# Two graph-transformer layers with attention and expert feed-forward blocks on 384 rows

A Trainium2 kernel in raw Bass, and a series of changes to it. Each change is traced through the code, then its result is given.

The kernel carries 384 rows of width 1024 in `xr`, as three blocks of 128 partitions, through two layers that hold attention, graph aggregation and eight-expert feed-forward parts. The sync engine streams weights into `ring`, eight slots of 1024 columns that the first expert layer reuses as `ringf`, while the tensor engine multiplies into the eight PSUM banks. The scalar engine evicts banks and evaluates `Exp`, `Ln`, `Sigmoid` and `Relu`, and the vector engine does normalisation, masks, routing and residual sums. The gpsimd engine gathers the rows of each expert through offsets in `idx`, with conditional overflow rounds for experts that receive more than 128 rows. Every order between engines is an explicit semaphore count, and dependent instructions on the vector, scalar and gpsimd engines go through `step`, which waits for each result, or behind another semaphore wait.

## The inputs

The reference program's inputs, by name, type and shape:

~~~text
x: float32 [384, 1024]
src: int32 [12288]
dst: int32 [12288]
edge_type_5: int32 [12288]
L0_gnn_edge_type_weights: float32 [4]
L0_gnn_wq: float32 [1024, 1024]
L0_gnn_bq: float32 [1024]
L0_gnn_wk: float32 [1024, 1024]
L0_gnn_bk: float32 [1024]
L0_gnn_wv: float32 [1024, 1024]
L0_gnn_bv: float32 [1024]
L0_gnn_wiq: float32 [1024, 1024]
L0_gnn_biq: float32 [1024]
L0_gnn_wik: float32 [1024, 1024]
L0_gnn_bik: float32 [1024]
L0_gnn_wiv: float32 [1024, 1024]
L0_gnn_biv: float32 [1024]
L0_gnn_wo: float32 [1024, 1024]
L0_gnn_bo: float32 [1024]
L0_mix_beta: float32 [16]
L0_mix_Wq: float32 [1024, 1024]
L0_mix_bq: float32 [1024]
L0_mix_Wk: float32 [1024, 1024]
L0_mix_bk: float32 [1024]
L0_mix_Wv: float32 [1024, 1024]
L0_mix_bv: float32 [1024]
L0_mix_Wo: float32 [1024, 1024]
L0_mix_bo: float32 [1024]
L0_ffn_wqkv: float32 [24, 1024]
L0_ffn_w1: float32 [8, 704, 1024]
L0_ffn_w2: float32 [8, 1024, 352]
L1_gnn_W: float32 [1024, 1024]
L1_gnn_a: float32 [1, 2048]
L1_mix_W_Q: float32 [1024, 1024]
L1_mix_W_K: float32 [1024, 1024]
L1_mix_W_V: float32 [1024, 1024]
L1_mix_W_fc: float32 [1024, 1024]
L1_mix_gamma: float32 [1024]
L1_mix_beta: float32 [1024]
L1_ffn_centroids: float32 [8, 1024]
L1_ffn_w1: float32 [8, 1024, 512]
L1_ffn_b1: float32 [8, 512]
L1_ffn_w2: float32 [8, 512, 1024]
L1_ffn_b2: float32 [8, 1024]
L1_ffn_gamma: float32 [8, 1024]
L1_ffn_beta: float32 [8, 1024]
~~~

## The kernel

This version passes the check below. Parts that the changes do not touch are left out, as marked.

~~~python
from contextlib import ExitStack
import numpy as np
import concourse.bass as bass
from concourse import mybir
F32 = mybir.dt.float32
F16 = mybir.dt.float16
BF16 = mybir.dt.bfloat16
I32 = mybir.dt.int32
U32 = mybir.dt.uint32
ALU = mybir.AluOpType
ACT = mybir.ActivationFunctionType
AX = mybir.AxisListType
P = 128
N = 384
NB = N // P
D = 1024
KB = D // P
HEADS = 16
DH = D // HEADS
EDGES = 12288
ET = EDGES // P
GT_ = 8
EG = ET // GT_
F0 = 352
NE = 8
F1 = 512
FB1 = F1 // P
SLOTS = 8
EPS = 1e-5
NEG = -1e30
CH_A = 0
CH_B = CH_A + 48
CH_O = CH_B + 24
CH_L1 = CH_O + 16
CH_F1 = CH_L1 + 40
CHUNKS = CH_F1 + 64
UPW = 2 * 2 * F0
CAP = 128
LAST = F0 - 2 * P
ROUNDS = NB - 1
C_BIAS = 0
C_BIV = 64
C_BETA = 72
C_B1 = 80
C_GAM = 112
C_BET = 176
C_EW = 240
NCOLS = 244
T_A = 8
T_B = T_A + 48
T_O = T_B + 16
T_LN2 = T_O + 8
T_LN3 = T_LN2 + 8
T_Q = T_LN3 + 8
T_MIX = T_Q + 8
T_FE = T_MIX + 8
EW, GL, G2, ZE, EL, AF = range(1, 7)
MIXED, ALBC, AFF, GTURN = range(1, 5)
DIAG, CETS, GATE, GDONE = range(1, 5)
# ... lines 60 to 88 left out
    def __init__(self, eng, sem):
        self.eng, self.sem, self.n, self.off = eng, sem, 0, 0
    def __call__(self, ins):
        self.n += 1
        ins.then_inc(self.sem, 1)
        self.eng.wait_ge(self.sem, self.off + self.n)
    def enter(self, turn, per):
        self.mark, self.per, self.off = self.n, per, turn * per
    def leave(self, turns):
        assert self.n - self.mark == self.per, (self.n, self.mark)
        self.n, self.off = self.mark + self.per * turns, 0
def program(nc, x, stream, c32, c16, cols_d, edges_d, up0_d, dn0_d, wqkv_d, cent_d,
            bo_g, bo_m, a_lr, gam_d, bet_d, b2_d,
            xs, ys, yo, out):
    with ExitStack() as ctx:
        def sb(name, shape, dt=F32):
            return ctx.enter_context(nc.sbuf_tensor(name, shape, dt))
        def sem(name):
            return ctx.enter_context(nc.semaphore(name))
# ... lines 108 to 111 left out
        Y = sb("Y", [P, 6, KB * N])
        G = sb("G", [P, 9216])
        mask = sb("mask", [P, NB, N])
        CT = sb("CT", [P, NB, N])
# ... lines 116 to 150 left out
        bank = [ctx.enter_context(nc.psum_tensor(f"bank{i}", [P, 512], F32)) for i in range(8)]
# ... lines 152 to 163 left out
        def YT(s):
            return Y[:, s, :].rearrange("p (k n) -> p k n", k=KB)
        def YN(s):
            return Y[:, s, :].rearrange("p (b d) -> p b d", b=NB)
# ... lines 168 to 248 left out
        M = Y[:, 1, 0:2 * NB * N].rearrange("p (h b n) -> p h b n", h=2, b=NB)
        S = G[:, 0:4 * NB * N].rearrange("p (u b n) -> p u b n", u=4, b=NB)
        PT = G[:, 4608:4608 + NB * N].rearrange("p (b n) -> p b n", b=NB)
# ... lines 252 to 266 left out
        CET = G[:, 1040:1040 + NB * N].rearrange("p (b n) -> p b n", b=NB)
        eT = G[:, 2304:2304 + NB * N].rearrange("p (b n) -> p b n", b=NB)
        dg = G[:, 3456:3456 + NB * P].rearrange("p (b n) -> p b n", b=NB)
        den = G[:, 3840:3840 + 2 * NB].rearrange("p (b j) -> p b j", b=NB)
        rden = G[:, 3850:3850 + 2 * NB].rearrange("p (b j) -> p b j", b=NB)
        rsm = G[:, 3860:3860 + NB]
        rsi = G[:, 3864:3864 + NB]
        a_l = Y[:, 5, 0:1024]
        a_r = Y[:, 5, 1024:2048]
        prod = Y[:, 5, 2048:3072]
        b2 = Y[0:NE, 5, 2048:3072]
        block = ctx.enter_context(nc.Block())
        @block.sync
        def _(sp):
            for b in range(NB):
                sp.dma_start(xr[:, b, :], x[b * P:(b + 1) * P, :]).then_inc(x_in, 16)
            def load(r, c):
                sp.dma_start(ring[:, r, :], stream[c]).then_inc(landed[r], 16)
            for r in range(SLOTS):
                load(r, r)
            with sp.Fori(1, CH_L1 // 8) as g:
                for r in range(SLOTS):
                    sp.wait_ge(chunk_used, 8 * g - 7 + r)
                    load(r, 8 * g + r)
            def load_up(e, j):
                sp.dma_start(ringf[:, j * UPW:(j + 1) * UPW], up0_d[e, j]).then_inc(up_in[j], 16)
            def load_dn(e):
                sp.dma_start(ringf[:, 6144:8192].rearrange("p (k n) -> p k n", k=2),
                             dn0_d[e, 0:2 * P, :].rearrange("(k p) n -> p k n", p=P)).then_inc(dn_in, 16)
                sp.dma_start(dnb, dn0_d[e, 2 * P:F0, :]).then_inc(dn_in, 16)
            for j in range(4):
                sp.wait_ge(chunk_used, CH_L1 - 8 + ((j + 1) * UPW - 1) // 1024 + 1)
                load_up(0, j)
            sp.wait_ge(chunk_used, CH_L1)
            load_dn(0)
            with sp.Fori(1, NE) as e:
                for j in range(4):
                    sp.wait_ge(M0.up_used, 4 * e - 3 + j)
                    load_up(e, j)
                sp.wait_ge(M0.dn_used, e)
                load_dn(e)
            sp.wait_ge(M0.up_used, 4 * NE)
            for r in range(6):
                load(r, CH_L1 + r)
            sp.wait_ge(M0.dn_used, NE)
            for r in range(6, 8):
                load(r, CH_L1 + r)
            with sp.Fori(CH_L1 // 8 + 1, CH_F1 // 8 + 1) as g:
                for r in range(SLOTS):
                    sp.wait_ge(chunk_used, 8 * g - 7 + r)
                    load(r, 8 * g + r)
            with sp.Fori(1, NE) as e:
                for r in range(SLOTS):
                    sp.wait_ge(M1s.up_used if r < 4 else M1s.dn_used, 4 * e - 3 + r % 4)
                    load(r, 8 * e + CH_F1 + r)
            for b in range(NB):
                sp.wait_ge(y_ready, b + 1)
                sp.dma_start(out[b * P:(b + 1) * P, :], xr[:, b, :]).then_inc(stored, 16)
            sp.wait_ge(stored, 16 * NB)
        @block.gpsimd
        def _(pool):
            step = Chain(pool, gstep)
            pool.wait_ge(rows_in, 32)
            step(pool.tensor_tensor(rows[:, 0, :], rows[:, 0, :], rows[:, 1, :], ALU.add))
            pool.wait_ge(xn_ready, NB)
            for b in range(NB):
                pool.tensor_tensor(xr[:, b, :], xr[:, b, :], rows[:, 0, :], ALU.add).then_inc(bias_added, 1)
            pool.wait_ge(bias_added, NB)
            pool.dma_start(rows[:, 0, :], gam_d.to_broadcast([P, D])).then_inc(rows2_in, 16)
            pool.dma_start(rows[:, 1, :], bet_d.to_broadcast([P, D])).then_inc(rows2_in, 16)
            for p in range(2):
                pool.wait_ge(t_evicted, T_B + 8 + p + 1)
                if p == 0:
                    pool.wait_ge(mask_ready, 1)
                pool.tensor_copy(qs[:, p, :], YT(0)[:, p, :])
                pool.tensor_copy(ks[:, p, :], YT(1)[:, p, :]).then_inc(staged, 1)
            pool.wait_ge(t_evicted, T_O)
            with pool.Fori(1, 4) as i:
                for p in range(2):
                    pool.wait_ge(scores_ready, 12 * i - 12 + 6 * p + 6)
                    pool.tensor_copy(qs[:, p, :], Y[:, 0, bass.ds((2 * i + p) * N, N)])
                    pool.tensor_copy(ks[:, p, :], Y[:, 1, bass.ds((2 * i + p) * N, N)]).then_inc(staged, 1)
            def gather(dst, src, col, done):
                pool.indirect_dma_start(dst, None, src, bass.IndirectOffsetOnAxis(ap=idx[:, col:col + 1], axis=0))\
                    .then_inc(done, 16)
            def experts(R, S, between):
                for e in range(NE):
                    pool.wait_ge(R.rows_known, 1 if e == 0 else 2)
                    if e == 0:
                        pool.wait_ge(xs_stored, 48 if S is M0 else 96)
                    else:
                        pool.wait_ge(S.xt_ready, 2 * e)
                    gather(Xg, xs, e, S.gathered)
                    if e == 0:
                        between()
            def give_back(R, S, choices):
                pool.wait_ge(R.dest_known, 1)
                pool.wait_ge(S.y_stored, 16 * NE)
                for b in range(NB):
                    for c in range(choices):
                        gather(back[:, c * NB + b, :], ys, 8 + c * NB + b, back_in[b])
            def overflow(R, S, kind, choices):
                for v in range(ROUNDS * NE):
# ... lines 370 to 372 left out
                    if kind == 0:
# ... lines 374 to 378 left out
                        pool.dma_start(dnb_over, dn0_d[e, 2 * P:F0, :]).then_inc(S.weights, 16)
                    else:
                        for r in range(SLOTS):
                            pool.dma_start(G[:, r * 1024:(r + 1) * 1024], stream[CH_F1 + 8 * e + r])\
                                .then_inc(S.weights, 16)
                    gather(Xg, xs, 16 + v, S.gathered)
# ... lines 385 to 388 left out
            def branch(R, layer):
                pool.wait_ge(R.flagged, 1)
                return pool.value_load(flag[0:1, layer:layer + 1])
            experts(R0, M0, lambda: None)
            over0 = branch(R0, 0)
            give_back(R0, M0, 2)
            with pool.If(over0 > 0):
                overflow(R0, O0, 0, 2)
# ... lines 397 to 400 left out
            def add_feats():
                pool.wait_ge(xh_ready, NB)
                for b in range(NB):
                    pool.tensor_tensor(xr[:, b, :], xr[:, b, :], xn[:, b, :], ALU.add).then_inc(feats_added, 1)
# ... lines 405 to 410 left out
        def _(act):
# ... lines 412 to 420 left out
            def seed(c):
                act.wait_ge(var_ready, c + 1)
                step(act.activation(lnv[:], ve[:], ACT.Ln))
                act.activation(rs0[:], lnv[:], ACT.Exp, scale=-0.5).then_inc(rstd_seed, 1)
# ... lines 425 to 438 left out
            seed(0)
            act.wait_ge(act_input, EW)
            act.activation(spw[:, 1, :], spw[:, 3, :], ACT.Ln).then_inc(act_output, 1)
            evict_transposes(0, 0, xnT)
# ... lines 443 to 482 left out
            def evict_N(base, dst, func, done):
                for half in range(2):
                    act.wait_ge(chunk_used, base + 4 * half + 4)
                    for b in range(NB):
                        act.activation(dst[:, b, half * 512:(half + 1) * 512],
                                       bank[2 + 3 * half + b][:], func).then_inc(done, 1)
            evict_N(CH_B + 16, YN(3), ACT.Copy, v2_done)
            def exps(h, u):
                for b in range(NB):
                    act.wait_ge(scores_read, 3 * h + b + 1)
                    act.activation(S[:, u, b, :], S[:, u, b, :], ACT.Exp, scale=-1.0, bias=nmx[:, u, b:b + 1],
                                   accum_out=rsum[:, u, b:b + 1]).then_inc(exp_done, 1)
            def turn_out(h, first=False):
                for mb in range(2):
                    act.wait_ge(pt_ready, 3 * h + mb + 1)
                    if mb == 0 and not first:
                        act.wait_ge(av_ready, h)
                    act.activation(PT[:, mb, :], bank[5 + mb][:, 0:N], ACT.Copy).then_inc(pt01, 1)
# ... lines 501 to 518 left out
            evict_transposes(T_LN2, 16, xnT)
            act.wait_ge(act_input, GL)
            act.activation(w[:, 200:392], w[:, 200:392], ACT.Exp).then_inc(act_output, 1)
            act.wait_ge(act_input, G2)
            act.activation(w[:, 0:3], w[:, 0:3], ACT.Exp).then_inc(act_output, 1)
            def store_rows(src):
                for b in range(NB):
                    act.dma_start(xs[b * P:(b + 1) * P, :], src[:, b, :]).then_inc(xs_stored, 16)
# ... lines 527 to 539 left out
            def act_hidden(S, v, kind, e):
                if kind == 0:
                    act.wait_ge(S.up_used, 4 * v + 4)
                    act.activation(sg, bank[2][:, 0:F0], ACT.Sigmoid).then_inc(S.sig_done, 1)
                else:
                    relu_T(S, v, e)
            def relu_T(S, v, e):
                act.wait_ge(S.ht_ready, v + 1)
                for f in range(FB1):
                    last = act.activation(hT[:, f, :], bank[4][:, f * P:(f + 1) * P], ACT.Relu,
                                          bias=cols[:, bass.ds(4 * e + C_B1 + f, 1)])
                last.then_inc(S.ht_done, 1)
            def output(S, v, kind, rows_out, free):
                act.wait_ge(S.dn_used, v + 1 if kind == 0 else 4 * v + 4)
                if free:
                    act.wait_ge(S.y_stored, 16 * v)
# ... lines 556 to 595 left out
            for m in range(KB):
                act.wait_ge(chunk_used, CH_L1 + 8 + m + 1)
                act.activation(YT(1)[:, m, :], bank[m % 2][:, 0:N], ACT.Sigmoid).then_inc(t_evicted, 1)
            act.wait_ge(act_input, ZE)
            act.activation(eT[:], eT[:], ACT.Exp).then_inc(act_output, 1)
            evict_N(CH_L1 + 16, YN(2), ACT.Sigmoid, k_done)
            act.wait_ge(act_input, EL)
            act.activation(Y[:, 5, :], Y[:, 5, :], ACT.Exp).then_inc(act_output, 1)
            evict_N(CH_L1 + 24, YN(3), ACT.Copy, v_done)
# ... lines 605 to 609 left out
            seed(5)
            act.wait_ge(act_input, AF)
            act.activation(w[:, 24:48], w[:, 216:240], ACT.Sigmoid).then_inc(act_output, 1)
            act.wait_ge(xh_ready, NB)
# ... lines 614 to 617 left out
        def _(pe):
# ... lines 619 to 626 left out
            def chunk_T(r, rhs, free, arrived, to):
                pe.wait_ge(landed[r], arrived)
                pe.wait_ge(t_evicted, free)
                for k in range(KB):
                    last = pe.matmul(bank[to][:, 0:N], ring[:, r, k * P:(k + 1) * P], rhs(k),
                                     start=(k == 0), stop=(k == KB - 1))
                last.then_inc(chunk_used, 1)
# ... lines 634 to 641 left out
            def layer_N(g, lhs, arrived, wait_half):
                for half in range(2):
                    wait_half(half)
                    for kk in range(4):
                        r = 4 * half + kk
                        chunk_N(r, lhs, 2 * kk, half, arrived(r), kk == 0, kk == 3)
            def tok(area):
                v = YT(area)
                return lambda k, b: v[:, k, b * P:(b + 1) * P]
            def xtok(k, b):
                return xnT[:, k, b * P:(b + 1) * P]
# ... lines 653 to 666 left out
            def layer_A(layer, before=None):
                keys(layer)
                for m in range(KB):
                    if before:
                        before(m)
                    chunk_T(m, lambda k: xnT[:, k, :], layer * 8 + m + T_A - 1, layer * 16 + 16, m % 2)
            with pe.Fori(0, 5) as layer:
                layer_A(layer)
            def head_sums(m):
                if m == 0:
                    pe.wait_ge(mixprod, 1)
                if m >= 2:
                    pe.wait_ge(mixs_taken, m - 1)
                pe.matmul(bank[2 + m % 2][:, 0:N], bd, YT(0)[:, m, :], start=True, stop=True).then_inc(mixs_ready, 1)
# ... lines 681 to 710 left out
            def free_b(half):
                if half == 0:
                    pe.wait_ge(codes_taken, 3 * EG + 3)
                else:
                    pe.wait_ge(ct_done, NB)
# ... lines 716 to 792 left out
            def route(R):
                A = w[:, 168:192].rearrange("p (b e) -> p b e", b=NB)
                pe.wait_ge(R.assigned, 1)
                for b in range(NB):
                    for a in range(b + 1):
                        pe.matmul(bank[2][:, 96 + b * 8:96 + b * 8 + 8], later if a == b else ones, A[:, a, :],
                                  start=(a == 0), stop=(a == b))
                for a in range(NB):
                    last = pe.matmul(bank[2][:, 120:128], ones, A[:, a, :], start=(a == 0), stop=(a == NB - 1))
                last.then_inc(R.ranked, 1)
                for e in range(NE):
                    pe.wait_ge(R.slots, e + 1)
                    for b in range(NB):
                        last = pe.matmul(bank[3 if e == 0 else 4][:, e:e + 1], slot[:, b, e, :], token[:, b:b + 1],
                                         start=(b == 0), stop=(b == NB - 1))
                    if e == 0 or e == NE - 1:
                        last.then_inc(R.listed, 1)
# ... lines 810 to 816 left out
            def up(S, v, kind, W, arrived):
                pe.wait_ge(S.xt_done, 2 * v + 2)
                for j in range(4):
                    arrived(j)
                    for k in range(2):
# ... lines 822 to 827 left out
                        else:
                            o = j * 1024 + k * 512
                            last = pe.matmul(bank[2][:], x_, W[:, o:o + 512], **se)
                    last.then_inc(S.up_used, 1)
            def turn_hidden(S, v, kind):
                pe.wait_ge(S.h_ready, v + 1)
                for f in range(3 if kind == 0 else 4):
                    n = LAST if kind == 0 and f == 2 else P
                    last = pe.transpose(bank[4][0:n, f * P:(f + 1) * P], hid[:, f * P:f * P + n], ident)
                last.then_inc(S.ht_ready, 1)
            def down(S, v, kind, W, Wb, arrived, free):
# ... lines 839 to 842 left out
                if kind == 0:
                    for half in range(2):
                        for f in range(3):
# ... lines 846 to 848 left out
                            last = pe.matmul(bank[5 + half][:], h_, w_, start=(f == 0), stop=(f == 2))
                    last.then_inc(S.dn_used, 1)
            pe.wait_ge(t_evicted, T_LN2 + 8)
            route(R0)
            def up_arrived0(e):
                return lambda j: pe.wait_ge(up_in[j], 16 * e + 16)
            def dn_arrived0(e):
                return lambda j: pe.wait_ge(dn_in, 32 * e + 32)
# ... lines 857 to 898 left out
            def down1(S, v, W, arrived, free):
# ... lines 900 to 902 left out
                for kk in range(2):
                    for half in range(2):
# ... lines 905 to 907 left out
                        for k in range(2):
                            last = pe.matmul(bank[5 + half][:], hT[:, 2 * kk + k, :],
                                             W[:, r * 1024 + k * 512:r * 1024 + (k + 1) * 512],
                                             start=(kk == 0 and k == 0), stop=(kk == 1 and k == 1),
                                             skip_group_check=True)
                        last.then_inc(S.dn_used, 1)
            pe_overflow(R0, O0, 0, 0)
            def arr(g):
                return lambda r: 16 * (CH_L1 // 8 + g + 1)
# ... lines 917 to 942 left out
            K, V = YN(2), YN(3)
# ... lines 944 to 987 left out
            def ring1(e):
                return lambda r: pe.wait_ge(landed[r], 16 * e + 16 * (CH_F1 // 8 + 1))
            turn_rows(M1s, 0)
            pe.wait_ge(b2_added, 6)
# ... lines 992 to 1009 left out
        def _(v):
            step = Chain(v, dstep)
            tt, ts, stt = v.tensor_tensor, v.tensor_scalar, v.scalar_tensor_tensor
            def rstds(c, src, waits=None):
                for b in range(NB):
                    if waits:
                        waits(b)
                    v.bn_stats(st[:, b, 0:6], src[:, b, 0:512])
                    step(v.bn_stats(st[:, b, 6:12], src[:, b, 512:1024]))
                    last = v.bn_aggr(mv[:, b, :], st[:, b, :])
                step(last)
                ts(ve[:], mv[:, :, 1], EPS, None, ALU.add).then_inc(var_ready, 1)
                v.wait_ge(var_ready, c + 1)
                v.wait_ge(rstd_seed, c + 1)
                step(tt(nwt[:], rs0[:], rs0[:], ALU.mult))
                step(tt(nwt[:], nwt[:], ve[:], ALU.mult))
                step(ts(nwt[:], nwt[:], -0.5, 1.5, ALU.mult, ALU.add))
                step(tt(rstd[:], rs0[:], nwt[:], ALU.mult))
            def normalise(dst, src, done):
                for b in range(NB):
                    ts(dst[:, b, :], src[:, b, :], mv[:, b, 0:1], rstd[:, b:b + 1],
                       ALU.subtract, ALU.mult).then_inc(done, 1)
# ... lines 1032 to 1041 left out
            step(tt(codef[:], codef[:], wts[:], ALU.add))
            stt(codef[:], codef[:], 3.0, digit, ALU.add, ALU.mult).then_inc(edges_ready, 2)
            v.wait_ge(edges_ready, 2)
            v.wait_ge(x_in, 16 * NB)
            rstds(0, xr)
            normalise(xn, xr, xn_ready)
            v.wait_ge(beta_exp, 2)
            ts(spw[:, 3, :], spw[:, 2, :], 1.0, None, ALU.add).then_inc(act_input, 1)
            step(ts(scale[:, 0:8], scale[:, 0:8], 0.125, None, ALU.mult))
            step(v.tensor_copy(scale[:, 8:16], scale[:, 0:8]))
# ... lines 1052 to 1054 left out
            tt(sbias[:], cols[:, C_BIAS:C_BIAS + 64], scale[:], ALU.mult).then_inc(cols_ready, 1)
            v.wait_ge(act_input, EW)
            v.wait_ge(act_output, EW)
            step(stt(spw[:, 3, :], spw[:, 3, :], -1.0, spw[:, 2, :], ALU.add, ALU.subtract))
            step(tt(spw[:, 1, :], spw[:, 1, :], spw[:, 3, :], ALU.subtract))
            step(stt(spw[:, 0, :], spw[:, 0, :], 0.0, spw[:, 1, :], ALU.max, ALU.add))
            def dedup(group, q):
                v.wait_ge(keys_ready, group + 1)
                v.wait_ge(edges_ready, group + 2)
                for t in range(GT_):
                    e = group * 8 + t
                    src = bank[4 + 2 * q + t // 4][:, (t % 4) * P:(t % 4 + 1) * P]
                    last = stt(junk[:, t, :], src, keyf[:, bass.ds(e, 1)], later, ALU.is_equal, ALU.mult,
                               accum_out=ndup[:, bass.ds(e, 1)])
                last.then_inc(edges_ready, 1)
            def dedups(layer):
                for q in range(2):
                    dedup(layer * 2 + q, q)
            dedups(0)
            with v.Fori(0, 2) as s:
                step.enter(s, 3)
                v.wait_ge(t_evicted, 8 * s + T_A + 8)
                z = Y[:, bass.ds(s, 1), :].rearrange("p a n -> p (a n)")
                stt(tmp[0], z, -1.0, z, ALU.mult, ALU.min).then_inc(sp_neg, 1)
                dedups(s + 1)
                v.wait_ge(sp_exp, s + 1)
                ts(tmp[0], tmp[1], 1.0, None, ALU.add).then_inc(sp_one, 1)
                v.wait_ge(sp_one, s + 1)
                v.wait_ge(sp_ln, s + 1)
                step(stt(tmp[0], tmp[0], -1.0, tmp[1], ALU.add, ALU.subtract))
                step(tt(tmp[2], tmp[2], tmp[0], ALU.subtract))
                step(stt(z, z, 0.0, tmp[2], ALU.max, ALU.add))
                step.leave(2)
            tt(Y[:, 0, :], Y[:, 0, :], Y[:, 1, :], ALU.mult).then_inc(mixprod, 1)
            with v.Fori(3, 6) as layer:
                dedups(layer)
            v.wait_ge(edges_ready, 2 + EG)
            step(stt(wts[:], ndup[:], 0.0, codef[:], ALU.is_equal, ALU.mult))
            v.wait_ge(mixprod, 1)
            v.memset(M[:], 0.0).then_inc(codes_taken, 3)
# ... lines 1095 to 1101 left out
            def onehots(g, q, first=False):
                if not first:
                    v.wait_ge(group_done, g - 1)
                for t in range(GT_):
                    e = g * 8 + t
                    v.tensor_scalar(onehot[:, q, t, 1, :], iota, srcf[:, bass.ds(e, 1)], wts[:, bass.ds(e, 1)],
                                    ALU.is_equal, ALU.mult)
                    v.tensor_scalar(onehot[:, q, t, 0, :], iota, srcf[:, bass.ds(e, 1)], None, ALU.is_equal)
                    v.tensor_scalar(onehot[:, q, t, 2, :], iota, dstf[:, bass.ds(e, 1)], None,
                                    ALU.is_equal).then_inc(oh_ready, 1)
            def take(g, half):
                v.wait_ge(codes_ready, g + 1)
                v.wait_ge(codes_taken, 3 * g + 3)
                for b in range(NB):
                    tt(M[:, half, b, :], bank[2 + b][:, 0:N], M[:, half, b, :], ALU.max).then_inc(codes_taken, 1)
            v.wait_ge(mixs_taken, 8)
            onehots(0, 0, True)
            onehots(1, 1, True)
            take(0, 0)
            take(1, 0)
            with v.Fori(1, EG // 4) as i:
                for q in range(2):
                    onehots(2 * i + q, q)
                take(2 * i, 0)
                take(2 * i + 1, 0)
            with v.Fori(EG // 4, EG // 2) as i:
                for q in range(2):
                    onehots(2 * i + q, q)
                take(2 * i, 1)
                take(2 * i + 1, 1)
            W9 = NB * N
            code = G[:, 0:W9]
            diag = G[:, W9:2 * W9]
            here = G[:, 2 * W9:3 * W9]
            kind_ = G[:, 3 * W9:4 * W9]
            pick = G[:, 4 * W9:5 * W9]
            mk = mask[:].rearrange("p b n -> p (b n)")
            M1 = Y[:, 1, 0:W9]
            M2 = Y[:, 1, W9:2 * W9]
            v.wait_ge(group_done, EG)
            v.wait_ge(codes_taken, 3 * EG + 3)
            step(stt(code, M2, 0.0, M1, ALU.is_equal, ALU.mult))
            tt(code, code, M2, ALU.add).then_inc(m_taken, 1)
            step(v.memset(diag, 0.0))
            for b in range(NB):
                last = v.tensor_copy(diag[:, b * N + b * P:b * N + (b + 1) * P], ident)
            step(last)
            v.wait_ge(m_taken, 1)
            step(stt(diag, code, 0.0, diag, ALU.is_equal, ALU.mult))
            step(ts(kind_.bitcast(I32), code.bitcast(I32), 21, 3, ALU.logical_shift_right, ALU.bitwise_and))
            step(v.tensor_copy(pick, kind_.bitcast(I32)))
            step(stt(kind_, diag, 3.0, pick, ALU.mult, ALU.add))
            step(stt(here, code, 0.0, diag, ALU.is_gt, ALU.add))
            for c in range(4):
                wc = spw[:, 0, c:c + 1]
                if c == 0:
                    step(ts(mk, kind_, 0.0, wc, ALU.is_equal, ALU.mult))
                else:
                    step(ts(pick, kind_, float(c), wc, ALU.is_equal, ALU.mult))
                    step(tt(mk, mk, pick, ALU.add))
            step(tt(mk, mk, here, ALU.mult))
            step(ts(here, here, -1.0, -NEG, ALU.add, ALU.mult))
            tt(mk, mk, here, ALU.add).then_inc(mask_ready, 1)
            v.wait_ge(mask_ready, 1)
            def read_scores(h, u, ahead):
                for b in range(NB):
                    v.wait_ge(scores_ready, 3 * h + b + 1)
                    if b == 0 and ahead:
                        v.wait_ge(pt_ready, 3 * h - 9)
                    v.memset(tick[:, 3 * u + b:3 * u + b + 1], 0.0)
                    v.tensor_tensor_reduce(out=S[:, u, b, :], in0=bank[2 + b][:, 0:N], in1=mask[:, b, :], scale=-1.0,
                                           scalar=3e38, op0=ALU.add, op1=ALU.min,
                                           accum_out=nmx[:, u, b:b + 1]).then_inc(scores_read, 1)
            def turn_out(h, first=False):
                v.wait_ge(pt_ready, 3 * h + 3)
                if not first:
                    v.wait_ge(av_ready, h)
                v.tensor_copy(PT[:, 2, :], bank[7][:, 0:N]).then_inc(pt2, 1)
            def take_av(h, u):
                v.wait_ge(exp_done, 3 * h + 3)
                step(v.reciprocal(rinv[:, u, :], rsum[:, u, :]))
                v.wait_ge(av_ready, h + 1)
                dst = xn[:, :, bass.ds(h * DH, DH)]
                tt(dst, bank[u % 2][:, 0:NB * DH].rearrange("p (b d) -> p b d", b=NB),
                   rinv[:, u, :].unsqueeze(2).to_broadcast([P, NB, DH]), ALU.mult).then_inc(av_taken, 1)
            v.wait_ge(t_evicted, T_A)
            read_scores(0, 0, False)
            read_scores(1, 1, False)
            for u in range(4):
                turn_out(u, u == 0)
                read_scores(u + 2, (u + 2) % 4, u >= 2)
                take_av(u, u)
            with v.Fori(1, 3) as i:
                step.enter(i - 1, 4)
                for u in range(4):
# ... lines 1197 to 1213 left out
            normalise(xn, xr, xn_ready)
            def small(a, n):
                return w[:, a:a + n]
            mx24 = small(400, 72)
            pr = small(200, 192)
            pr4 = pr.rearrange("p (b e j) -> p b e j", b=NB, e=NE)
            pr3 = pr.rearrange("p (b j) -> p b j", j=NE)
            m24 = small(480, 24)
            s24 = small(504, 24)
            l24 = small(528, 24)
            lg = small(24, 24)
            lg3 = lg.rearrange("p (b e) -> p b e", b=NB)
            gat = small(72, 24)
            gat3 = gat.rearrange("p (b e) -> p b e", b=NB)
            m1, m2, i1, dlt = small(3, 3), small(6, 3), small(9, 3), small(0, 3)
            eq = small(96, 24)
            eq3 = eq.rearrange("p (b e) -> p b e", b=NB)
            oh1 = small(120, 24).rearrange("p (b e) -> p b e", b=NB)
            oh2 = small(144, 24).rearrange("p (b e) -> p b e", b=NB)
            def bc(t, n=NE):
                return t.unsqueeze(2).to_broadcast([P, NB, n])
            def first_max(l3, mx, dst, i1=i1):
                step(v.tensor_reduce(mx, l3, AX.X, ALU.max))
                step(tt(eq3, l3, bc(mx), ALU.is_equal))
                step(stt(eq, eq, -100.0, k32[:, 514:538], ALU.mult, ALU.add))
                step(v.tensor_reduce(i1, eq3, AX.X, ALU.min))
                step(ts(i1, i1, 100.0, None, ALU.add))
                step(tt(dst, iota8, bc(i1), ALU.is_equal))
# ... lines 1242 to 1246 left out
            def b3(t):
                return t.rearrange("p (b e) -> p b e", b=NB)
            def one_hot_slots(e, where):
                for b in range(NB):
                    last = ts(slot[:, b, e, :], iota[:, 0:CAP], where[:, b * 8 + e:b * 8 + e + 1], None, ALU.is_equal)
                return last
            def route(R):
                v.wait_ge(R.ranked, 1)
                v.tensor_reduce(cmax, bank[2][:, 120:128], AX.X, ALU.max)
                step(v.tensor_copy(rank, bank[2][:, 96:120]))
                step(stt(posm, rank, 1.0, small(168, 24), ALU.add, ALU.mult))
                step(ts(posm, posm, -1.0, None, ALU.add))
                for e in range(NE):
                    one_hot_slots(e, posm).then_inc(R.slots, 1)
                    if e == 0:
                        v.wait_ge(R.listed, 1)
                        v.tensor_copy(idx[:, 0:1], bank[3][:, 0:1]).then_inc(R.rows_known, 1)
                v.wait_ge(R.listed, 2)
                v.tensor_copy(idx[:, 1:8], bank[4][:, 1:8]).then_inc(R.rows_known, 1)
                step(ts(cmax, cmax, float(CAP), None, ALU.is_gt))
                col_ = 0 if R is R0 else 1
                v.tensor_copy(flag[:, col_:col_ + 1], cmax).then_inc(R.flagged, 1)
            def rows_back(oh, rows_, c, score, out_):
                step(tt(b3(ohk), oh, b3(inr), ALU.mult))
                step(tt(t24, ohk, rows_, ALU.mult))
                step(v.tensor_reduce(kept[:, 3 * c:3 * c + 3], b3(ohk), AX.X, ALU.add))
                step(v.tensor_reduce(dest[:, 3 * c:3 * c + 3], b3(t24), AX.X, ALU.add))
                step(tt(out_[:, 3 * c:3 * c + 3], kept[:, 3 * c:3 * c + 3], score, ALU.mult))
            def scores(R, ohs, ss):
# ... lines 1276 to 1279 left out
                n = NB * len(ohs)
                v.tensor_copy(idx[:, 8:8 + n], dest[:, 0:n]).then_inc(R.dest_known, 1)
            def v_hidden(S, v_, kind, chain):
                if kind == 0:
# ... lines 1284 to 1289 left out
                else:
                    v.wait_ge(S.up_used, 4 * v_ + 4)
                    v.tensor_copy(hid, bank[2][:]).then_inc(S.h_ready, 1)
            def v_experts(S, kind):
# ... lines 1294 to 1299 left out
            def v_overflow(R, S, kind, layer, choices):
# ... lines 1301 to 1303 left out
                with v.If(over > 0):
                    for r in range(ROUNDS):
# ... lines 1306 to 1311 left out
                        v.wait_ge(R.over_listed, r + 1)
                        v.tensor_copy(idx[:, 16 + 8 * r:24 + 8 * r], bank[3 + r][:, 0:8]).then_inc(R.over_known, 1)
                    chain(ts(posr, rank, 2.0 * CAP, float((NE - 1) * CAP), ALU.is_ge, ALU.mult))
                    chain(stt(rowid, rowid, -float(CAP), posr, ALU.add, ALU.add))
# ... lines 1316 to 1322 left out
                    n = NB * choices
                    v.tensor_copy(idx[:, 32:32 + n], dest[:, 0:n]).then_inc(R.over_known, 1)
                    v.memset(tick[:, 0:1], 0.0).then_inc(S.turn, 1)
                    with v.Fori(0, ROUNDS) as r:
# ... lines 1327 to 1336 left out
                    for m in range(n):
                        b = m % NB
                        v.wait_ge(S.back, 16 * m + 16)
                        v.wait_ge(S.turn, ROUNDS * NE + m + 1)
                        stt(xr[:, b, :], Xg, sco[:, m:m + 1], xr[:, b, :], ALU.mult, ALU.add).then_inc(S.turn, 1)
                    v.wait_ge(S.turn, ROUNDS * NE + n + 1)
            v.wait_ge(pe_output, MIXED)
# ... lines 1344 to 1349 left out
            step(v.tensor_reduce(m24, pr3, AX.X, ALU.max))
            tt(pr3, pr3, m24.unsqueeze(2).to_broadcast([P, 24, NE]), ALU.subtract).then_inc(act_input, 1)
            v.wait_ge(act_output, GL)
            step(v.tensor_reduce(s24, pr3, AX.X, ALU.add))
# ... lines 1354 to 1362 left out
            tt(A3, oh1, oh2, ALU.add).then_inc(R0.assigned, 1)
            tt(dlt, m2, m1, ALU.subtract).then_inc(act_input, 1)
            route(R0)
            v.wait_ge(act_output, G2)
# ... lines 1367 to 1372 left out
            for b in range(NB):
                v.wait_ge(back_in[b], 32)
                for c in range(2):
                    ins = stt(xr[:, b, :], back[:, c * NB + b, :], sc[:, c * NB + b:c * NB + b + 1], xr[:, b, :],
                              ALU.mult, ALU.add)
                    if c == 0:
# ... lines 1379 to 1390 left out
            for b in range(NB):
                last = ts(dg[:, b, :], ident, al[:, b:b + 1], None, ALU.mult)
            last.then_inc(pe_input, 1)
            v.wait_ge(pe_output, ALBC)
            for b in range(NB):
                last = ts(CET[:, b, :], bank[0][:, 0:N], ar[:, b:b + 1], -1.0, ALU.add, ALU.mult)
            step(last)
            stt(eT[:], CET[:], 0.1, CET[:], ALU.mult, ALU.min).then_inc(act_input, 1)
            v.wait_ge(act_output, ZE)
            tt(CET[:], CT[:], eT[:], ALU.mult).then_inc(pe_input, 1)
# ... lines 1401 to 1404 left out
            v.wait_ge(agg_ready, 1)
            step(ts(rsm, bank[1][:, 0:NB], 1e-5, None, ALU.add))
            step(v.reciprocal(rsi, rsm))
            t_ = YN(4)
            for b in range(NB):
                v.wait_ge(agg_ready, b + 1)
                ts(t_[:, b, 0:512], bank[2 + b][:], rsi[:, b:b + 1], None, ALU.mult)
                ts(t_[:, b, 512:1024], bank[5 + b][:], rsi[:, b:b + 1], None, ALU.mult).then_inc(agg_taken, 1)
            v.wait_ge(agg_taken, NB)
            ts(Y[:, 5, :], Y[:, 4, :], 0.0, None, ALU.min).then_inc(act_input, 1)
            v.wait_ge(act_output, EL)
            xf = xr[:].rearrange("p b d -> p (b d)")
            step(stt(xf, Y[:, 4, :], 0.0, xf, ALU.max, ALU.add))
            step(stt(xf, Y[:, 5, :], -1.0, xf, ALU.add, ALU.add))
            for a in range(8):
                v.wait_ge(kv_ready, a + 1)
                tt(kvbd[:, a, :], bank[a % 2][:, 0:130], bdx, ALU.mult).then_inc(kv_taken, 1)
            for a in range(8):
                v.wait_ge(num_ready, a + 1)
                if a:
                    v.wait_ge(num_taken, a)
                nd = bank[a % 2][:, 0:390].rearrange("p (b c) -> p b c", b=NB)
                step(ts(den[:], nd[:, :, 128:130], 1e-8, None, ALU.add))
                step(v.reciprocal(rden[:], den[:]))
                for j in range(2):
                    last = tt(YN(2)[:, :, a * P + j * DH:a * P + (j + 1) * DH], nd[:, :, j * DH:(j + 1) * DH],
                              rden[:, :, j:j + 1].to_broadcast([P, NB, DH]), ALU.mult)
                last.then_inc(num_taken, 1)
            for half in range(2):
                v.wait_ge(chunk_used, CH_L1 + 32 + 4 * half + 4)
                for b in range(NB):
                    sl = slice(half * 512, (half + 1) * 512)
                    tt(YN(3)[:, b, sl], bank[2 + 3 * half + b][:], xn[:, b, sl], ALU.add).then_inc(zf_done, 1)
            rstds(3, YN(3), lambda b: v.wait_ge(zf_done, 4 + b))
            z3 = YN(3)
            for b in range(NB):
                step(stt(z3[:, b, :], z3[:, b, :], mv[:, b, 0:1], rows[:, 0, :], ALU.subtract, ALU.mult))
                step(stt(xr[:, b, :], z3[:, b, :], rstd[:, b:b + 1], xr[:, b, :], ALU.mult, ALU.add))
            rstds(4, xr)
            normalise(xn, xr, xn_ready)
            v.wait_ge(xn_ready, 4 * NB)
            rstds(5, xn)
            normalise(YN(2), xn, xh_ready)
            v.wait_ge(pe_output, AFF)
            v.tensor_copy(small(216, 24), bank[2][:, 0:24]).then_inc(act_input, 1)
            v.wait_ge(act_input, AF)
            aff = small(216, 24).rearrange("p (b e) -> p b e", b=NB)
            first_max(aff, small(204, 3), oh1)
            v.tensor_copy(A3, oh1).then_inc(R1.assigned, 1)
            route(R1)
            v.wait_ge(act_output, AF)
            tt(gat, small(120, 24), small(24, 24), ALU.mult).then_inc(pe_input, 1)
            v.wait_ge(pe_input, GATE)
            step(v.tensor_reduce(m1, gat3, AX.X, ALU.add))
            scores(R1, [oh1], [m1])
            v.wait_ge(pe_output, GTURN)
            v.tensor_copy(GTr[:], bank[7][0:NE, 0:N]).then_inc(pe_input, 1)
            v.wait_ge(feats_added, NB)
            for n in range(6):
                half, b = n // NB, n % NB
                v.wait_ge(b2_ready, n + 1)
                d = xr[:, b, half * 512:(half + 1) * 512]
                tt(d, d, bank[2 + n][:], ALU.add).then_inc(b2_added, 1)
            v_experts(M1s, 1)
            v.wait_ge(b2_added, 6)
            v_overflow(R1, O1, 1, 1, 1)
            for b in range(NB):
                v.wait_ge(back_in[b], 48)
                stt(xr[:, b, :], back[:, b, :], sc[:, b:b + 1], xr[:, b, :], ALU.mult, ALU.add).then_inc(y_ready, 1)
def t_chunks(a):
    m = a.shape[1] // P
    return np.ascontiguousarray(a.reshape(KB, P, m, P).transpose(2, 1, 0, 3)).reshape(m, P, 1024)
def n_chunks(a):
    k = a.shape[0] // 256
    return np.ascontiguousarray(a.reshape(k, 2, P, 2, 512).transpose(0, 3, 2, 1, 4)).reshape(k, 2, P, 1024)
def halves(*mats):
    cs = [n_chunks(a) for a in mats]
    return [c[:, h] for h in range(2) for c in cs]
def weight_stream(I):
    parts = [t_chunks(I[n].T) for n in ("L0_mix_Wq", "L0_mix_Wk", "L0_mix_Wv", "L0_gnn_wq", "L0_gnn_wk", "L0_gnn_wv",
# ... lines 1485 to 1496 left out
def constants():
# ... lines 1498 to 1503 left out
    iota8 = np.tile(np.arange(NE, dtype=f) + 100, (P, NB))
    digit = np.tile(np.ldexp(f(1), 3 * (np.arange(ET) % 48) - 72).astype(f), (P, 1))
    ebase = np.tile(np.arange(NE, dtype=f) * CAP, (P, NB))
    c32 = np.concatenate([ident, bd, headcol, later, np.ones((P, P), f), iota8, digit, ebase], 1)
    token = np.arange(N).reshape(NB, P).T
    c16 = np.concatenate([np.tile(np.arange(N), (P, 1)), ident, ident * N, token], 1).astype(np.float16)
    return c32, c16
def kernel(**inputs):
    import concourse.bacc as bacc
    from concourse.bass_utils import run_bass_kernel_spmd as run
    I = {k: np.asarray(a) for k, a in inputs.items()}
    c32, c16 = constants()
    def col(a, m=KB):
        return a.reshape(m, P).T
    cols = np.concatenate(
        [col(I[n]) for n in ("L0_mix_bq", "L0_mix_bk", "L0_mix_bv", "L0_gnn_bq", "L0_gnn_bk", "L0_gnn_bv",
                             "L0_gnn_biq", "L0_gnn_bik", "L0_gnn_biv")]
        + [col(np.repeat(I["L0_mix_beta"], DH)), col(I["L1_ffn_b1"], 32), col(I["L1_ffn_gamma"], 64),
           col(I["L1_ffn_beta"], 64), np.tile(I["L0_gnn_edge_type_weights"], (P, 1))], 1)
# ... lines 1523 to 1536 left out
    args = [nc.dram_tensor("in_" + k, a.shape, mybir.dt.from_np(a.dtype), kind="ExternalInput").ap()
            for k, a in arrays.items()]
    for name, n in (("xs", N), ("ys", NE * CAP), ("yo", ROUNDS * NE * CAP)):
        args.append(nc.dram_tensor(name, (n, D), F32, kind="Internal").ap())
    out = nc.dram_tensor("out", (N, D), F32, kind="ExternalOutput").ap()
# ... lines 1542 to 1545 left out
~~~

## The check

Each version is built for the chip and then run in the instruction-level simulator with its race detector on. The run must end, and the outputs must be finite and agree with the reference within bounds. A version can fail by a data race (a PSUM bank conflict among them), a semaphore race, a deadlock, NaN or inf, wrong values, a read of memory that it has not written, or a refusal by the build. The simulator fills memory that was never written with NaN and refuses most reads of bytes that still belong to an earlier tile.

## Change 1, to the kernel above

~~~diff
--- before.py
+++ after.py
@@ -1133,7 +1133,7 @@
             code = G[:, 0:W9]
             diag = G[:, W9:2 * W9]
             here = G[:, 2 * W9:3 * W9]
-            kind_ = G[:, 3 * W9:4 * W9]
+            idx = G[:, 3 * W9:4 * W9]
             pick = G[:, 4 * W9:5 * W9]
             mk = mask[:].rearrange("p b n -> p (b n)")
             M1 = Y[:, 1, 0:W9]
@@ -1148,16 +1148,16 @@
             step(last)
             v.wait_ge(m_taken, 1)
             step(stt(diag, code, 0.0, diag, ALU.is_equal, ALU.mult))
-            step(ts(kind_.bitcast(I32), code.bitcast(I32), 21, 3, ALU.logical_shift_right, ALU.bitwise_and))
-            step(v.tensor_copy(pick, kind_.bitcast(I32)))
-            step(stt(kind_, diag, 3.0, pick, ALU.mult, ALU.add))
+            step(ts(idx.bitcast(I32), code.bitcast(I32), 21, 3, ALU.logical_shift_right, ALU.bitwise_and))
+            step(v.tensor_copy(pick, idx.bitcast(I32)))
+            step(stt(idx, diag, 3.0, pick, ALU.mult, ALU.add))
             step(stt(here, code, 0.0, diag, ALU.is_gt, ALU.add))
             for c in range(4):
                 wc = spw[:, 0, c:c + 1]
                 if c == 0:
-                    step(ts(mk, kind_, 0.0, wc, ALU.is_equal, ALU.mult))
+                    step(ts(mk, idx, 0.0, wc, ALU.is_equal, ALU.mult))
                 else:
-                    step(ts(pick, kind_, float(c), wc, ALU.is_equal, ALU.mult))
+                    step(ts(pick, idx, float(c), wc, ALU.is_equal, ALU.mult))
                     step(tt(mk, mk, pick, ALU.add))
             step(tt(mk, mk, here, ALU.mult))
             step(ts(here, here, -1.0, -NEG, ALU.add, ALU.mult))
~~~

The change renames the vector block's local `kind_`, a slice of `G` used in building the mask, to `idx`. Two things are to be checked: whether every `idx` in `route`, `scores` and `v_overflow` denotes the buffer from which `gather` takes its row offsets, and whether the shift, copy and comparisons that fill `mk` all use the same slice of `G`.

`route`, `scores` and `v_overflow` are nested inside the vector block's `_(v)`. Python binds a name assigned anywhere in a function to that function, and nested functions reading the name take that binding. `W9` is 3 × 384 = 1152, so `idx = G[:, 3 * W9:4 * W9]` makes their `idx` columns 3456–4607 of `G`. `gather` stands in the gpsimd block, so its `idx[:, col:col + 1]` still names the offset buffer. The mask code is consistent: the shift, the copy, `stt` and the four comparisons all use the same slice, so `mk` is unchanged.

In `route(R0)`, `v.tensor_copy(idx[:, 0:1], bank[3][:, 0:1])` therefore writes `G` column 3456, yet still increments `R.rows_known`. The gpsimd engine passes `rows_known` 1 and `xs_stored` 48, and `gather(Xg, xs, e, S.gathered)` with `e` = 0 reads column 0 of the offset buffer, whose filling copy went to `G`. Columns 1–7, and 8–13 in `give_back`, have the same gap. Column 0 is met first because `experts` starts at `e` = 0, and its offsets were never written.

Verdict: it reads memory that it has not written, or goes out of bounds.

Result: the version read memory that it had not written, or went out of bounds.

~~~text
RuntimeError: Attempt to read data for sbuf tensor idx (id: 33) accessed memory that's uninitialized
~~~

## Change 2, to the kernel above

~~~diff
--- before.py
+++ after.py
@@ -299,12 +299,17 @@
                 load_up(0, j)
             sp.wait_ge(chunk_used, CH_L1)
             load_dn(0)
-            with sp.Fori(1, NE) as e:
+            def next_up(e):
                 for j in range(4):
                     sp.wait_ge(M0.up_used, 4 * e - 3 + j)
                     load_up(e, j)
-                sp.wait_ge(M0.dn_used, e)
-                load_dn(e)
+            next_up(1)
+            with sp.Fori(2, NE) as e:
+                next_up(e)
+                sp.wait_ge(M0.dn_used, e - 1)
+                load_dn(e - 1)
+            sp.wait_ge(M0.dn_used, NE - 1)
+            load_dn(NE - 1)
             sp.wait_ge(M0.up_used, 4 * NE)
             for r in range(6):
                 load(r, CH_L1 + r)
@@ -315,10 +320,19 @@
                 for r in range(SLOTS):
                     sp.wait_ge(chunk_used, 8 * g - 7 + r)
                     load(r, 8 * g + r)
-            with sp.Fori(1, NE) as e:
-                for r in range(SLOTS):
-                    sp.wait_ge(M1s.up_used if r < 4 else M1s.dn_used, 4 * e - 3 + r % 4)
+            def next_w1(e):
+                for r in range(4):
+                    sp.wait_ge(M1s.up_used, 4 * e - 3 + r)
                     load(r, 8 * e + CH_F1 + r)
+            def next_w2(e):
+                for r in range(4, 8):
+                    sp.wait_ge(M1s.dn_used, 4 * e - 7 + r)
+                    load(r, 8 * e + CH_F1 + r)
+            next_w1(1)
+            with sp.Fori(2, NE) as e:
+                next_w1(e)
+                next_w2(e - 1)
+            next_w2(NE - 1)
             for b in range(NB):
                 sp.wait_ge(y_ready, b + 1)
                 sp.dma_start(out[b * P:(b + 1) * P, :], xr[:, b, :]).then_inc(stored, 16)
~~~

The change reorders the sync engine's weight loads in both expert layers, so that expert `e`'s first-matrix loads precede expert `e - 1`'s second-matrix loads. Two things are to be checked: whether the tensor engine can reach each `up_used` count without second-matrix weights still queued behind that wait, and whether each `dn_used` threshold ensures that the region being reloaded has had its last read.

`up` increments `up_used` four times per expert. In trip `e`, `next_up(e)` waits for counts 4e-3 to 4e, the up products of expert e-1, whose weights were issued one step earlier. The down products of e-1 use hidden rows made from those up products, so they stand behind them on the tensor queue. Only down products through e-2 can stand in front, and their weights are issued: `load_dn(0)` before the loop, `load_dn(e - 2)` in the trip before. In layer 1, expert 0's eight chunks come with `g` = 16 and `next_w2(e - 2)` precedes `next_w1(e)`, so the same counts are reachable.

`M0.dn_used` rises once per expert, on the last down matmul. Count e-1 therefore closes expert e-2, the previous user of columns 6144–8191 and `dnb`, before `load_dn(e - 1)`. The Trainium skill's page "TensorE: Matmul & The Clock Gate" says matmuls complete in program order, so that increment covers the earlier reads. In `next_w2`, 4e-7+r equals the kernel's 4e-3+r%4 for r = 4 to 7. Each load keeps its own threshold.

Verdict: it passes the check.

Result: the version passed the check.

## Change 3, to the kernel above

~~~diff
--- before.py
+++ after.py
@@ -299,12 +299,17 @@
                 load_up(0, j)
             sp.wait_ge(chunk_used, CH_L1)
             load_dn(0)
-            with sp.Fori(1, NE) as e:
+            def next_up(e):
                 for j in range(4):
                     sp.wait_ge(M0.up_used, 4 * e - 3 + j)
                     load_up(e, j)
-                sp.wait_ge(M0.dn_used, e)
-                load_dn(e)
+            next_up(1)
+            with sp.Fori(2, NE) as e:
+                next_up(e)
+                sp.wait_ge(M0.dn_used, e - 1)
+                load_dn(e - 1)
+            sp.wait_ge(M0.dn_used, NE - 1)
+            load_dn(NE - 1)
             sp.wait_ge(M0.up_used, 4 * NE)
             for r in range(6):
                 load(r, CH_L1 + r)
~~~

The change reorders the first expert layer's loads on the sync engine, so that `next_up(e)` precedes `load_dn(e - 1)`, with the first and last steps outside the loop. Two things are to be checked: whether each `load_dn` follows the last read of the previous expert's weights in `ringf` and `dnb`, and whether `M0.up_used` can reach each awaited count without down weights not yet issued.

`load_dn` writes `ringf` columns 6144–8191 and `dnb`. `down` with kind 0 puts one increment of `S.dn_used` on the last matmul of an expert, after both halves, and the Trainium skill's page "TensorE: Matmul & The Clock Gate" says matmuls complete in program order. Count e-1 therefore means that experts 0 to e-2 have read their down weights, and `load_dn(e - 1)` waits for exactly that: 1 before `load_dn(1)`, 7 before `load_dn(7)`. The earlier `load_up(e, j)` writes only columns 0–5631, each piece behind its own `up_used` count.

`next_up(1)` waits for counts 1 to 4, expert 0's up products, which need no down weights. Trip `e` waits for 4e-3 to 4e, expert e-1's up products. Expert e-1's down products use hidden rows made from these, so they stand later on the tensor queue. At most the down products through e-2 stand earlier, and `load_dn(0)` or the preceding trip's `load_dn(e - 2)` has issued their weights. The closing wait for 32 follows `load_dn(7)`, so no awaited count depends on an unissued load.

Verdict: it passes the check.

Result: the version passed the check.
